# A change to a kernel

A Trainium2 kernel in raw Bass. Each change is traced through the code before it is run; then its result is given, and at the end why.

## The inputs

The reference program's inputs, by name, type and shape:

~~~text
x: float32 [625, 512]
src: int32 [10625]
dst: int32 [10625]
edge_type_3: int32 [10625]
node_type_3: int32 [625]
L0_gnn_W_rel: float32 [3, 512, 512]
L0_gnn_b_rel: float32 [3, 512]
L0_gnn_W_self: float32 [3, 512, 512]
L0_gnn_b_self: float32 [3, 512]
L0_mix_Wqkv: float32 [1536, 512]
L0_mix_temperature: float32 [8, 1, 1]
L0_mix_Wproj: float32 [512, 512]
L0_mix_bproj: float32 [512]
L0_ffn_switch_w: float32 [16, 512]
L0_ffn_switch_b: float32 [16]
L0_ffn_expert_w: float32 [16, 512, 512]
L0_ffn_expert_b: float32 [16, 512]
~~~

## The kernel

This version passes the check below. Parts that the changes do not touch are left out, as marked.

~~~python
import concourse.bass as bass
from concourse import mybir
from contextlib import ExitStack
def gps_layer_kernel(
    nc: bass.Bass,
    x: bass.AP,
    src: bass.AP,
    dst: bass.AP,
    edge_type: bass.AP,
    node_type: bass.AP,
    W_rel: bass.AP,
    b_rel: bass.AP,
# ... lines 13 to 23 left out
):
    F32, F16, I32, U32 = mybir.dt.float32, mybir.dt.float16, mybir.dt.int32, mybir.dt.uint32
# ... lines 26 to 28 left out
    P = 128
    N, D = x.shape
    NE = src.shape[0]
    R = W_rel.shape[0]
    NTY = W_self.shape[0]
    H = temperature.shape[0]
    DH = D // H
    EX = switch_w.shape[0]
    CAP = int(1.2 * N / EX)
    NT = (N + P - 1) // P
    TAIL = N - (NT - 1) * P
    NP = NT * P
    KC = D // P
    HP = D // P
    EPS = 1e-5
    WS = 256.0
    RS = 1.0 / WS
    WIN = 32
# ... lines 47 to 49 left out
    GE = J * P
    NG = -(-NE // GE)
    NG += NG % 2
    EPAD = NG * GE
    EC = 85
    EP = NE // EC
    assert EP * EC == NE and EP <= P and NE + GE <= EPAD
    NOKEY = 5000.0
# ... lines 58 to 64 stand in the diff
            return ctx.enter_context(nc.sbuf_tensor(name, shape, dt))
        def sem(name):
            return ctx.enter_context(nc.semaphore(name))
        NSTAGE, NSPLIT = 3, 4
        x_sb = sb("x_sb", [P, NT, D], F32)
        xs = sb("xs", [P, NT, D], F32)
# ... lines 71 to 75 left out
        early = sb("early", [P, 12288], F32)
        k_sb = early[:, 0:2560].rearrange("p (t d) -> p t d", t=NT)
        v_sb = early[:, 2560:5120].rearrange("p (t d) -> p t d", t=NT)
        q_sb = early[:, 5120:7680].rearrange("p (t d) -> p t d", t=NT)
        qnT = early[:, 7680:10240].rearrange("p (g n) -> p g n", g=HP)
        projT = early[:, 10240:12288].rearrange("p (g n) -> p g n", g=HP)
# ... lines 82 to 112 stand in the diff
        sel_row = sb("sel_row", [P, NTY + 1, P], F16)
        brow = sb("brow", [P, D], F32)
# ... lines 115 to 128 left out
        stats = sb("stats", [P, NT, 6], F32)
        mv = sb("mv", [P, NT, 2], F32)
        sd = sb("sd", [P, 4, NT], F32)
        den = sb("den", [P, 2, NT, H], F32)
# ... lines 133 to 145 stand in the diff
            return [("turn", m, kc) for kc in range(KC)]
        def directs(m):
# ... lines 148 to 150 left out
        def weave(main, between):
            done, mixed = 0, []
            for i, task in enumerate(main):
                upto = -(-len(between) * (i + 1) // len(main))
                mixed += [task] + between[done:upto]
                done = upto
# ... lines 157 to 166 stand in the diff
        TASKS += [("p", g) for g in range(HP)]
        TASKS += weave(tiles("y"), directs("s0"))
# ... lines 169 to 183 stand in the diff
                self.filled, self.act, self.dve = sem(name + "_filled"), sem(name + "_act"), sem(name + "_dve")
            def add(self, task, readers):
                self.first[task] = len(self.readers)
                self.readers.append(readers)
            def bank(self, task):
                return self.banks[self.first[task] % len(self.banks)]
            def count(self, u, reader):
                return sum(reader in r for r in self.readers[:u + 1])
            def wait_filled(self, eng, task):
                eng.wait_ge(self.filled, self.first[task] + 1)
            def wait_act(self, eng, task):
                eng.wait_ge(self.act, self.count(self.first[task], "A"))
            def wait_free(self, eng, task):
                u = self.first[task] - len(self.banks)
                if u >= 0:
                    self.wait_use(eng, u)
            def wait_emptied(self, eng, task):
                self.wait_use(eng, self.first[task])
            def wait_use(self, eng, u):
                if "D" in self.readers[u]:
                    eng.wait_ge(self.dve, self.count(u, "D"))
                else:
                    eng.wait_ge(self.act, self.count(u, "A"))
        tr, mr = Ring(tbank, "turn"), Ring(mbank, "prod")
        MM_READERS = {"k": "A", "q": "A", "v": "D", "r": "AD", "s": "D"}
        for task in TASKS:
# ... lines 210 to 223 stand in the diff
                for t in range(NT):
                    for r in range(NTY):
# ... lines 226 to 229 left out
        place = [(whi[i][:], wlo[i][:]) for i in range(NSPLIT)]
        def kdn(ap):
            return ap.rearrange("p (k n) -> p k n", k=KC)
        for o in (8192, 10240):
            place.append((kdn(early[:, o:o + 1024].bitcast(F16)), kdn(early[:, o + 1024:o + 2048].bitcast(F16))))
# ... lines 235 to 247 stand in the diff
            return ("self", NT - 1, int(m[1])) if m[0] == "s" else ("mm", m, NT - 1)
        BEFORE = {}
# ... lines 250 to 256 left out
        s_const = sem("constants")
        s_edge = sem("edges_in")
        s_step = sem("dve_step")
        s_mv = sem("variance_ready")
        s_sd = sem("deviation_ready")
# ... lines 262 to 272 left out
        s_gk = sem("group_keys_in")
        s_oh = sem("onehots_ready")
# ... lines 275 to 280 stand in the diff
        s_cum = sem("positions_ready")
# ... lines 282 to 297 stand in the diff
        def stage_of(m):
            return stage[MATS.index(m) % NSTAGE]
        def wait_stage(eng, m):
            i = MATS.index(m)
            eng.wait_ge(s_w[i % NSTAGE], 16 * (i // NSTAGE + 1))
# ... lines 303 to 306 left out
        def wait_split(eng, m):
            if ("turn", m, KC - 1) in tr.first:
                tr.wait_emptied(eng, ("turn", m, KC - 1))
            else:
                eng.wait_ge(s_dlo, DIRECT.index(("direct", m, 1)) + 1)
# ... lines 312 to 320 stand in the diff
                if t == NT - 1:
                    sp.wait_ge(s_const, 2)
                sp.dma_start(x_sb[0:rows(t), t, :], x[t * P:t * P + rows(t), :]).then_inc(s_x[t], 16)
# ... lines 324 to 330 left out
            for i, m in enumerate(MATS):
                if i >= NSTAGE:
                    old = MATS[i - NSTAGE]
                    if ("turn", old, KC - 1) in tr.first:
                        tr.wait_filled(sp, ("turn", old, KC - 1))
                    else:
                        sp.wait_ge(s_dlo, DIRECT.index(("direct", old, 1)) + 1)
# ... lines 338 to 346 stand in the diff
            def link(ins):
                steps[0] += 1
                ins.then_inc(s_pool, 1)
                pool.wait_ge(s_pool, steps[0])
            link(nc.gpsimd.memset(ident[:], 0.0))
            nc.gpsimd.affine_select(out=ident[:], in_=ident[:], compare_op=ALU.not_equal, fill=1.0, base=0,
                                    pattern=[[-1, P]], channel_multiplier=1).then_inc(s_const, 1)
            nc.gpsimd.memset(x_sb[:, NT - 1, :], 0.0).then_inc(s_const, 1)
# ... lines 355 to 373 left out
            pool.dma_start(swb[:], switch_b.unsqueeze(0).to_broadcast([P, EX])).then_inc(s_par, 16)
# ... lines 375 to 377 left out
            nc.gpsimd.affine_select(out=sel_rel[:], in_=sel_rel[:], compare_op=ALU.not_equal, fill=WS,
                                    base=-(N - (NT - 1) * P), pattern=[[-1000, R], [1, P]], channel_multiplier=1000)
            nc.gpsimd.affine_select(out=sel_row[:, 0:NTY, :], in_=sel_row[:, 0:NTY, :], compare_op=ALU.not_equal,
                                    fill=WS, base=-R, pattern=[[-1, NTY], [0, P]], channel_multiplier=1)
            nc.gpsimd.affine_select(out=sel_row[:, NTY, :], in_=sel_row[:, NTY, :], compare_op=ALU.not_equal,
# ... lines 383 to 391 stand in the diff
            pool.dma_start(key_dram[1, 0:NE].rearrange(flat, c=EC), ef[0:EP, 3, :]).then_inc(s_kst, 16)
            for k in range(2):
                pool.dma_start(key_dram[k:k + 1, NE:EPAD], padk).then_inc(s_kst, 16)
# ... lines 395 to 399 left out
            with pool.Fori(0, NW) as w:
                start = pool.value_load(limi[0:1, bass.ds(w, 1)], min_val=0, max_val=NE)
# ... lines 402 to 442 stand in the diff
                tr.wait_free(pe, task)
                for i, chunk in enumerate(chunks):
                    last = nc.tensor.transpose(tr.bank(task)[:, i, :], chunk, ident[:])
                last.then_inc(tr.filled, 1)
            def row_chunks(rows_of):
                return [rows_of[:, kc * P:(kc + 1) * P] for kc in range(KC)]
# ... lines 449 to 469 left out
            def self_product(t, r):
                u = mr.first[("self", 0, r)]
                pe.wait_ge(mr.dve, t * NTY + mr.count(u - 3, "D"))
                split_product(mr.bank(("self", 0, r))[:], f"s{r}", bass.ds(t * P, P), sel_row[:, r, :])\
                    .then_inc(mr.filled, 1)
            pe.wait_ge(s_const, 1)
            for task in TASKS:
# ... lines 477 to 497 left out
                elif kind == "kv":
                    mr.wait_free(pe, task)
                    mr.wait_emptied(pe, ("mm", "k", NT - 1))
                    mr.wait_emptied(pe, ("mm", "v", NT - 1))
                    for g in range(HP):
                        c = slice(g * P, (g + 1) * P)
                        for t in range(NT):
                            last = nc.tensor.matmul(mr.bank(task)[:, c], v_sb[:, t, c], k_sb[:, t, c],
                                                    start=(t == 0), stop=(t == NT - 1))
                    last.then_inc(mr.filled, 1)
# ... lines 508 to 517 stand in the diff
                    if i == 0:
                        pe.wait_ge(s_cnt, 1)
                        nc.tensor.matmul(abank[0][:, 0:NW], onesf[:], cnt[:], start=True, stop=True)\
                            .then_inc(s_cntp, 1)
                elif kind == "p":
                    if i == 0:
                        mr.wait_emptied(pe, ("kv",))
                        tr.wait_emptied(pe, ("turn", "p", KC - 1))
# ... lines 526 to 528 left out
                elif kind == "y":
# ... lines 530 to 536 left out
                    for part in (brow_hi, brow_lo):
                        last = nc.tensor.matmul(mr.bank(task)[:], sel_row[:, NTY, :], part[:],
                                                start=False, stop=False, skip_group_check=True)
                    last.then_inc(mr.filled, 1)
                elif kind == "ab":
                    for r in range(NTY):
                        wait_split(pe, f"s{r}")
                    pe.wait_ge(s_lim, 1)
                    ordered = pe.value_load(limi[0:1, NW:NW + 1], min_val=0, max_val=1)
# ... lines 546 to 556 stand in the diff
                                pe.wait_ge(s_abf, pair * 2 + b + 1)
                                for o in range(2):
# ... lines 559 to 567 left out
                elif kind == "sw":
                    tr.wait_free(pe, task)
                    for kc in range(KC):
                        last = nc.tensor.transpose(tr.bank(task)[:, 0, kc * EX:(kc + 1) * EX],
# ... lines 572 to 587 stand in the diff
                elif kind == "lo":
                    tr.wait_emptied(pe, ("lx", i))
                    for kc in range(KC):
                        last = nc.tensor.matmul(abank[0][:, i * EX:(i + 1) * EX], xfT[:, i % 2, kc, :],
# ... lines 592 to 597 stand in the diff
                            last = nc.tensor.matmul(abank[1][:, t * EX:(t + 1) * EX],
# ... lines 599 to 615 stand in the diff
        @block.scalar
        def _(act):
            def flat(bank):
                return bank[:].rearrange("p k n -> p (k n)")
            act.wait_ge(s_mv, 1)
# ... lines 621 to 631 stand in the diff
                    bank = tr.bank(task)
                    if kind == "turn" and task[1] == "p":
                        ins = nc.scalar.activation(projT[:, i, :], flat(bank), ACT.Copy)
                    elif kind == "turn":
                        ins = nc.scalar.activation(hi_of(task[1])[:, i, :], flat(bank), ACT.Copy, scale=WS)
                    elif kind == "x":
                        ins = nc.scalar.activation(xhi[:, :, i * P:(i + 1) * P], bank[:], ACT.Copy)
                    elif kind == "qt":
                        ins = nc.scalar.activation(qnT[:, :, i * P:(i + 1) * P], bank[:], ACT.Copy)
# ... lines 641 to 653 stand in the diff
                        wait_place(act, m)
                        wait_stage(act, m)
# ... lines 656 to 658 left out
                elif kind == "bias":
                    act.wait_ge(s_par, 9 * 16)
                    nc.scalar.activation(brow_hi[:], brow[:], ACT.Copy, scale=WS).then_inc(s_bhi, 1)
                elif kind == "mm" and task[1][0] in "kqr":
                    m = task[1]
                    mr.wait_filled(act, task)
                    if m[0] == "r":
                        nc.scalar.activation(xr[:, 0, int(m[1]) * NT + i, :], mr.bank(task)[:], ACT.Copy,
                                             scale=RS).then_inc(mr.act, 1)
                    else:
                        nc.scalar.activation((k_sb if m == "k" else q_sb)[:, i, :], mr.bank(task)[:], ACT.Relu,
                                             scale=RS * RS).then_inc(mr.act, 1)
                elif kind == "ks":
                    mr.wait_filled(act, task)
                    nc.scalar.activation(ksumB, mr.bank(task)[:], ACT.Copy).then_inc(mr.act, 1)
                elif kind == "p":
                    mr.wait_filled(act, task)
# ... lines 676 to 682 stand in the diff
                        v = abank[b][:, 0:NT * R * WIN].rearrange("p (s r d) -> p s r d", s=NT, r=R)
                        nc.scalar.activation(counts[:, :, :, bass.ds(w * WIN, WIN)], v, ACT.Copy)\
# ... lines 685 to 692 left out
                    with act.Else():
                        with act.Fori(0, NW // 2) as pair:
# ... lines 695 to 703 stand in the diff
                elif kind == "ex" and i == KC - 1:
                    e, u = task[1], ("ex", task[1])
                    if e >= 2:
                        mr.wait_emptied(act, ("ex", e - 2))
# ... lines 708 to 716 stand in the diff
            def link(ins):
                steps[0] += 1
                ins.then_inc(s_step, 1)
                dve.wait_ge(s_step, steps[0])
            V = nc.vector
            def deviation(c, n):
                link(V.reciprocal(sd[:, 2, c:c + n], sd[:, 1, c:c + n]))
                link(V.tensor_tensor(sd[:, 2, c:c + n], sd[:, 2, c:c + n], sd[:, 0, c:c + n], ALU.mult))
                link(V.tensor_tensor(sd[:, 2, c:c + n], sd[:, 2, c:c + n], sd[:, 1, c:c + n], ALU.add))
                link(V.reciprocal(sd[:, 3, c:c + n], sd[:, 2, c:c + n]))
# ... lines 727 to 790 left out
            for task in TASKS:
# ... lines 792 to 851 left out
                elif kind == "ab":
# ... lines 853 to 867 left out
                    with dve.Else():
                        with dve.Fori(0, NW) as w:
                            with dve.Fori(0, NG // 2) as gp:
                                for o in range(2):
                                    dve.wait_ge(s_ohf, w * NG + gp * 2 + o + 1)
                                    kg = gkeys[:, :, bass.ds(gp * 2 + o, 1), :]
                                    onehots(o, w, kg[:, 0], kg[:, 1].rearrange("p w j -> p j w"))
# ... lines 875 to 897 stand in the diff
                                         abank[0][:, 0:NT * EX].rearrange("p (t e) -> p t e", t=NT),
                                         swb[:].unsqueeze(1).to_broadcast([P, NT, EX]), ALU.add))
# ... lines 900 to 905 left out
                    V.tensor_tensor(oh16[:], ie, rt[:, 2, :].unsqueeze(2).to_broadcast([P, NT, EX]),
                                    ALU.is_equal).then_inc(s_oh16, 1)
                    V.tensor_tensor(lg[:, 2, :, :], lg[:, 0, :, :], top, ALU.subtract).then_inc(s_exd, 1)
                elif kind == "route":
# ... lines 910 to 914 left out
                    link(V.tensor_scalar(rt[:, 4, :], rt[:, 3, :], float(CAP), None, ALU.is_lt))
                    link(V.tensor_scalar(rt[:, 5, :], rt[:, 2, :], float(EX), None, ALU.add))
# ... lines 917 to 960 stand in the diff
def kernel(**inputs):
    import numpy as _np
# ... lines 963 to 967 left out
    for name in _INS:
        a = _np.ascontiguousarray(inputs[name])
        arrays[f"in_{name}_dram"] = a
        args.append(nc.dram_tensor(f"in_{name}_dram", a.shape, _mybir.dt.from_np(a.dtype), kind="ExternalInput").ap())
    shape = inputs['x'].shape
    args.append(nc.dram_tensor("out_0_dram", shape, _mybir.dt.float32, kind="ExternalOutput").ap())
# ... lines 974 to 976 left out
~~~

## The check

Each version is built for the chip and then run in the instruction-level simulator with its race detector on. The run must end, and the outputs must be finite and agree with the reference within bounds. A version can fail by a data race, a semaphore race, a deadlock, NaN or inf, wrong values, a read of memory that it has not written, or a refusal by the build. The simulator fills memory that was never written with NaN and refuses most reads of bytes that still belong to an earlier tile.

## Change 1, to the kernel above

~~~diff
--- before.py
+++ after.py
@@ -58,7 +58,9 @@
     CS = 48
     HALF = 64
     NBT = EX // 2
-    OOB = 100000.0
+    EH = EX // 2
+    assert CAP <= CS and EH * CS <= D
+    OOB = 100000
     ctx = ExitStack()
     with ctx:
         def sb(name, shape, dt):
@@ -82,31 +84,30 @@
         onehot_s = early[:, 0:3200].bitcast(F16).rearrange("p (b j n) -> p b j n", b=2, j=J)
         onehot_d = early[:, 3200:3680].bitcast(F16).rearrange("p (b j r d) -> p b j r d", b=2, j=J, r=R)
         bias_tok = early[:, 0:2560].rearrange("p (t d) -> p t d", t=NT)
-        gath = early[:, 2560:5120].rearrange("p (t d) -> p t d", t=NT)
+        xf = early[:, 2560:5120].bitcast(F16).rearrange("p (h t d) -> p h t d", h=2, t=NT)
         xfT = early[:, 5120:6144].rearrange("p (b k n) -> p b k n", b=2, k=KC)
         ylow = early[:, 6144:7168].rearrange("p (b d) -> p b d", b=2)
         yexp = early[:, 7168:8192].rearrange("p (b d) -> p b d", b=2)
         prod = xs[:, 0:2, :]
         Pm = xs[:, 0:HP, :]
         xr = sb("xr", [P, 2, R * NT, D], F16)
-        buf_sb = xr[:].rearrange("p h t d -> p (h t d)")[:, 0:NBT * D * 2].bitcast(F32)\
-            .rearrange("p (i d) -> p i d", i=NBT)
+        slot_of = xr[:].rearrange("p h t d -> p (h t d)")[:, 0:NT * EX * CS].rearrange("p (t s) -> p t s", t=NT)
         at_sb = sb("at_sb", [P, R * NT, NP], F16)
         bT = at_sb[:].rearrange("p t n -> p (t n)")[:, 0:KC * EX * P]\
             .rearrange("p (k e c) -> p k e c", k=KC, e=EX)
         attnT = sb("attnT", [P, HP, P], F32)
         ksumB = xs[:, NT - 1, :]
+        k_sum = xs[:, NT - 2, :]
         pre = at_sb[:].rearrange("p t n -> p (t n)").bitcast(F32)
-        zero = pre[:, 0:D]
-        edges = pre[:, D:D + 4 * EC].bitcast(I32).rearrange("p (a c) -> p a c", a=4)
-        ef = pre[:, D + 4 * EC:D + 8 * EC].rearrange("p (a c) -> p a c", a=4)
-        cmp = pre[:, D + 8 * EC:D + 10 * EC].rearrange("p (a c) -> p a c", a=2)
-        padk = pre[0:1, D + 10 * EC:D + 10 * EC + EPAD - NE]
+        edges = pre[:, 0:4 * EC].bitcast(I32).rearrange("p (a c) -> p a c", a=4)
+        ef = pre[:, 4 * EC:8 * EC].rearrange("p (a c) -> p a c", a=4)
+        cmp = pre[:, 8 * EC:10 * EC].rearrange("p (a c) -> p a c", a=2)
+        padk = pre[0:1, 10 * EC:10 * EC + EPAD - NE]
         ident = sb("ident", [P, P], F32)
         onesf = sb("onesf", [P, P], F32)
         ones16 = sb("ones16", [P, P], F16)
         tri16 = sb("tri16", [P, P], F16)
-        iota_s = sb("iota_s", [P, NP], F16)
+        iota_s = sb("iota_s", [P, EX * CS], F16)
         iota_d = sb("iota_d", [P, R, NP], F16)
         iota_e = sb("iota_e", [P, EX], F32)
         sel_rel = sb("sel_rel", [P, R, P], F16)
@@ -133,13 +134,15 @@
         lg = sb("lg", [P, 4, NT, EX], F32)
         oh16 = sb("oh16", [P, NT, EX], F16)
         rt = sb("rt", [P, 12, NT], F32)
-        slots = sb("slots", [P, 3, NT], I32)
+        slots = sb("slots", [P, 2, NT], I32)
+        token = sb("token", [P, NT, 2], F32)
+        owner = sb("owner", [P, NBT, 2], F32)
+        nobody = sb("nobody", [P, NBT, 2], I32)
         tbank = [ctx.enter_context(nc.psum_tensor(f"tbank{i}", [P, KC, P], F32)) for i in range(3)]
         mbank = [ctx.enter_context(nc.psum_tensor(f"mbank{i}", [P, D], F32)) for i in range(3)]
         abank = [ctx.enter_context(nc.psum_tensor(f"abank{i}", [P, D], F32)) for i in range(2)]
         key_dram = nc.dram_tensor("key_scratch", (2, EPAD), F32, kind="Internal").ap()
-        buf_dram = nc.dram_tensor("buf_scratch", (EX * CS, D), F32, kind="Internal").ap()
-        y_dram = nc.dram_tensor("y_scratch", (EX * CS, D), F32, kind="Internal").ap()
+        owner_dram = nc.dram_tensor("owner_scratch", (NBT * P, 2), F32, kind="Internal").ap()
         EXPERTS = [f"e{e}" for e in range(EX)]
         MATS = ["k", "v", "q", "r0", "p", "r1", "r2", "s0", "s1", "s2"] + EXPERTS
         def turns(m):
@@ -157,10 +160,10 @@
             return mixed
         def expert(e):
             return [("ex", e, kc) for kc in range(KC)]
-        AHEAD = 8
+        AHEAD = 9
         TASKS = turns("k") + tiles("x") + weave(tiles("mm", "k"), turns("v"))
         TASKS += weave(tiles("mm", "v"), turns("q") + [("bias",)])
-        TASKS += [("kv",), ("ks",)]
+        TASKS += [("ks",), ("kv",)]
         TASKS += weave(tiles("mm", "q"), directs("r0") + [("edge",)] + turns("p"))
         TASKS += weave(tiles("mm", "r0"), directs("r1") + tiles("den"))
         TASKS += weave(tiles("mm", "r1"), directs("r2") + tiles("qt") + [("lim",)])
@@ -169,15 +172,28 @@
         TASKS += weave(tiles("mm", "r2"), directs("s1") + directs("s2") + turns("e0") + [("sw",)] + turns("e1"))
         TASKS += turns("e2")
         TASKS += [("ab",)]
-        TASKS += [("agg", 0)] + turns("e3") + [("agg", 1), ("lx", 0)] + turns("e4") + [("agg", 2), ("lo", 0), ("lx", 1)]
-        TASKS += turns("e5")[0:3] + [("agg", 3), ("lo", 1), ("lx", 2)] + turns("e5")[3:4] + turns("e6")[0:2]
-        TASKS += [("agg", 4), ("lo", 2), ("lx", 3)] + turns("e6")[2:4] + [("lo", 3)] + turns("e7")[0:2] + [("lx", 4)]
-        TASKS += [("lo", 4), ("cum",)] + turns("e7")[2:4] + [("route",)]
-        TASKS += [("bt", 0)]
+        AGGPARTS = 5
+        between = [[t] for t in turns("e3") + turns("e4") + turns("e5") + turns("e6")]
+        for t in range(NT):
+            for part in range(AGGPARTS):
+                TASKS += [("agg", t, part)]
+                if part >= 1 and between:
+                    TASKS += between.pop(0)
+                if part == 2 and t >= 1:
+                    TASKS += [("lx", t - 1)]
+                if part == 3 and t >= 1:
+                    TASKS += [("lo", t - 1)]
+        TASKS += turns("e7") + [("lx", NT - 1), ("lo", NT - 1), ("cum",)] + turns("e8") + [("route",)]
+        def dispatch(half):
+            return [("dp", half, part, kc) for kc in range(KC) for part in range(2)]
+        TASKS += dispatch(0)
+        beside = dispatch(1)
         for e in range(EX):
-            if e % 2 == 0 and e // 2 + 1 < NBT:
-                TASKS += [("bt", e // 2 + 1)]
-            TASKS += weave(expert(e), turns(f"e{e + AHEAD}") if e + AHEAD < EX else [])
+            other = turns(f"e{e - 1 + AHEAD}") if 1 <= e <= EX - AHEAD else []
+            if e < 4:
+                other = other + beside[2 * e:2 * e + 2]
+            TASKS += weave(expert(e), other)
+            TASKS += [("base", t) for t in range(NT) if t // 2 + 1 == e]
         class Ring:
             def __init__(self, banks, name):
                 self.banks, self.readers, self.first = banks, [], {}
@@ -210,14 +226,18 @@
             kind = task[0]
             if kind == "turn":
                 tr.add(task, "A" if task[1] == "p" else "AD")
-            elif kind in ("x", "bt"):
+            elif kind == "x":
                 tr.add(task, "AD")
+            elif kind == "dp":
+                tr.add(task, "D" if task[2] else "A")
             elif kind in ("qt", "sw", "lx"):
                 tr.add(task, "A")
             elif kind == "mm":
                 mr.add(task, MM_READERS[task[1][0]])
-            elif kind in ("kv", "y", "agg"):
+            elif kind in ("kv", "y"):
                 mr.add(task, "D")
+            elif kind == "agg" and task[2] == AGGPARTS - 1:
+                mr.add(("agg", task[1]), "D")
             elif kind in ("ks", "p"):
                 mr.add(task, "A")
             elif kind == "ab":
@@ -235,13 +255,15 @@
         place.append((kdn(xhi[:].rearrange("p k n -> p (k n)")[:, 0:KC * D]),
                       kdn(xlo[:].rearrange("p k n -> p (k n)")[:, 0:KC * D])))
         xr_flat = xr[:].rearrange("p h t d -> p (h t d)")
-        behind = NBT * D * 2
-        place.append((kdn(xr_flat[:, behind:behind + KC * D]), kdn(xr_flat[:, behind + KC * D:behind + 2 * KC * D])))
+        for i in range(2):
+            o = NT * EX * CS + i * 2 * KC * D
+            place.append((kdn(xr_flat[:, o:o + KC * D]), kdn(xr_flat[:, o + KC * D:o + 2 * KC * D])))
         PLACE = {"k": 0, "v": 1, "q": 2, "r0": 3, "r1": 0, "r2": 1, "s0": 2, "s1": 3, "s2": 4,
-                 "e0": 5, "e1": 0, "e2": 1, "e3": 2, "e4": 3, "e5": 4, "e6": 6, "e7": 7}
+                 "e0": 5, "e1": 0, "e2": 1, "e3": 2, "e4": 3, "e5": 4, "e6": 6, "e7": 7, "e8": 8}
         for e in range(AHEAD, EX):
             PLACE[f"e{e}"] = PLACE[f"e{e - AHEAD}"]
-        FREED = {4: ("y", NT - 1), 5: ("y", NT - 1), 6: ("self", NT - 1, NTY - 1), 7: ("agg", NT - 1)}
+        FREED = {4: ("y", NT - 1), 5: ("y", NT - 1), 6: ("self", NT - 1, NTY - 1), 7: ("agg", NT - 1),
+                 8: ("agg", NT - 1)}
         def last_use(m):
             if m[0] == "e":
                 return ("ex", int(m[1:]))
@@ -275,6 +297,7 @@
         s_ohf = sem("onehots_free")
         s_ab = sem("window_summed")
         s_abf = sem("window_bank_free")
+        s_ksum = sem("keys_summed")
         s_qn = sem("queries_scaled")
         s_lgp = sem("logits_ready")
         s_oh16 = sem("routes_ready")
@@ -282,16 +305,18 @@
         s_exd = sem("logits_shifted")
         s_exp = sem("exp_ready")
         s_slot = sem("slots_ready")
-        s_zero = sem("buffers_zeroed")
-        s_scat = sem("tokens_scattered")
-        s_buf = sem("buffers_in")
+        s_xhi = sem("tokens_hi")
+        s_xlo = sem("tokens_lo")
+        s_sel = sem("slot_onehots_ready")
+        s_init = sem("owners_cleared")
+        s_scat = sem("owners_scattered")
+        s_own = sem("owners_in")
         s_bt = sem("token_bias_in")
-        s_yst = [sem(f"expert_out{i}") for i in range(2)]
-        s_g = sem("tokens_gathered")
-        s_fin = sem("result_ready")
+        s_base = sem("base_ready")
+        s_add = [sem(f"results_added{i}") for i in range(2)]
+        s_scaled = sem("results_scaled")
         s_out = sem("stored")
         s_pool = sem("pool_step")
-        N_CONST = 6
         block = ctx.enter_context(nc.Block())
         def rows(t):
             return TAIL if t == NT - 1 else P
@@ -312,9 +337,11 @@
         def wait_place(eng, m):
             if BEFORE[m] is not None:
                 mr.wait_filled(eng, BEFORE[m])
-        def store_expert(eng, e):
-            mr.wait_emptied(eng, ("ex", e))
-            eng.dma_start(y_dram[e * CS:(e + 1) * CS, :], yexp[0:CS, e % 2, :]).then_inc(s_yst[e % 2], 16)
+        def slots_in(task):
+            return tr.bank(task)[:].rearrange("p k n -> p (k n)")[:, 0:EH * CS]
+        def dispatched(task):
+            _, half, part, kc = task
+            return bT[:, kc, half * EH:(half + 1) * EH, part * HALF:part * HALF + CS]
         @block.sync
         def _(sp):
             for t in range(NT):
@@ -338,9 +365,11 @@
                 sp.dma_start(stage_of(m)[:], source[m].rearrange("(k p) n -> p k n", p=P))\
                   .then_inc(s_w[i % NSTAGE], 16)
             for t in range(NT):
-                sp.wait_ge(s_fin, t + 1)
-                sp.dma_start(out[t * P:t * P + rows(t), :], gath[0:rows(t), t, :]).then_inc(s_out, 16)
+                sp.wait_ge(s_base, t + 1)
+                sp.dma_start(out[t * P:t * P + rows(t), :], x_sb[0:rows(t), t, :]).then_inc(s_out, 16)
             sp.wait_ge(s_out, 16 * NT)
+            for i in range(2):
+                sp.wait_ge(s_add[i], 16 * NBT // 2)
         @block.gpsimd
         def _(pool):
             steps = [0]
@@ -383,9 +412,18 @@
                                     fill=RS, base=-R - NTY, pattern=[[0, P]], channel_multiplier=1)
             nc.gpsimd.memset(attnT[:], 0.0)
             nc.gpsimd.memset(onesf[:], 1.0).then_inc(s_const, 1)
-            nc.gpsimd.iota(iota_s[:], [[1, NP]], base=0, channel_multiplier=0, allow_small_or_imprecise_dtypes=True)
+            nc.gpsimd.iota(iota_s[:], [[1, EX * CS]], base=0, channel_multiplier=0, allow_small_or_imprecise_dtypes=True)
             nc.gpsimd.iota(iota_d[:], [[NP, R], [1, NP]], base=0, channel_multiplier=0,
                            allow_small_or_imprecise_dtypes=True).then_inc(s_const, 1)
+            for t in range(1, NT):
+                mr.wait_emptied(pool, ("mm", "k", t))
+                link(nc.gpsimd.tensor_tensor(k_sum, k_sb[:, 0, :] if t == 1 else k_sum, k_sb[:, t, :], ALU.add))
+            pool.sem_inc(s_ksum, 1)
+            nc.gpsimd.iota(iota_e[:], [[1, EX]], base=-EX, channel_multiplier=0,
+                           allow_small_or_imprecise_dtypes=True)
+            link(nc.gpsimd.memset(ones16[:], 1.0))
+            nc.gpsimd.affine_select(out=tri16[:], in_=ones16[:], compare_op=ALU.is_gt, fill=0.0, base=0,
+                                    pattern=[[1, P]], channel_multiplier=-1).then_inc(s_const, 1)
             link(nc.gpsimd.memset(padk, NOKEY))
             pool.wait_ge(s_ekey, 1)
             pool.dma_start(key_dram[0, 0:NE].rearrange(flat, c=EC), ef[0:EP, 0, :]).then_inc(s_kst, 16)
@@ -402,41 +440,38 @@
                 pool.dma_start(wkeys[:, bass.ds(w, 1), :, :].rearrange("p w k j -> p (w k) j"),
                                key_dram[:, bass.ds(start, GE)].rearrange("k (p j) -> p k j", j=J))\
                     .then_inc(s_wk, 16)
-            nc.gpsimd.iota(iota_e[:], [[1, EX]], base=-EX, channel_multiplier=0,
-                           allow_small_or_imprecise_dtypes=True)
-            link(nc.gpsimd.memset(ones16[:], 1.0))
-            nc.gpsimd.affine_select(out=tri16[:], in_=ones16[:], compare_op=ALU.is_gt, fill=0.0, base=0,
-                                    pattern=[[1, P]], channel_multiplier=-1)
-            nc.gpsimd.memset(zero, 0.0).then_inc(s_const, 1)
-            pool.wait_ge(s_const, 5)
-            for i in range(EX * CS // P):
-                pool.dma_start(buf_dram[i * P:(i + 1) * P, :], zero).then_inc(s_zero, 16)
-            mr.wait_emptied(pool, ("agg", NT - 1))
-            nc.gpsimd.memset(buf_sb[:], 0.0).then_inc(s_const, 1)
-            pool.wait_ge(s_zero, 16 * (EX * CS // P))
+            nc.gpsimd.memset(nobody[:], OOB).then_inc(s_const, 1)
+            nc.gpsimd.iota(token[:, :, 0].bitcast(I32), [[P, NT]], base=0, channel_multiplier=1)\
+                .then_inc(s_const, 1)
+            pool.wait_ge(s_const, 7)
+            pool.dma_start(owner_dram.rearrange("(i p) c -> p i c", p=P), nobody[:].bitcast(F32))\
+                .then_inc(s_init, 16)
+            pool.wait_ge(s_init, 16)
             pool.wait_ge(s_slot, 1)
             for t in range(NT):
                 n = rows(t)
-                pool.indirect_dma_start(buf_dram, bass.IndirectOffsetOnAxis(ap=slots[0:n, 0, t:t + 1].bitcast(U32), axis=0),
-                                        xs[0:n, t, :], None, bounds_check=EX * CS - 1, oob_is_err=False)\
+                pool.indirect_dma_start(bias_tok[0:n, t, :], None, expert_b,
+                                        bass.IndirectOffsetOnAxis(ap=slots[0:n, 1, t:t + 1].bitcast(U32), axis=0),
+                                        bounds_check=EX - 1, oob_is_err=False).then_inc(s_bt, 16)
+            for t in range(NT):
+                n = rows(t)
+                pool.indirect_dma_start(owner_dram, bass.IndirectOffsetOnAxis(ap=slots[0:n, 0, t:t + 1].bitcast(U32), axis=0),
+                                        token[0:n, t, :], None, bounds_check=NBT * P - 1, oob_is_err=False)\
                     .then_inc(s_scat, 16)
             pool.wait_ge(s_scat, 16 * NT)
-            pool.wait_ge(s_const, N_CONST)
-            bv = buf_dram.rearrange("(i two c) d -> two c i d", two=2, c=CS)
-            for h in range(2):
-                pool.dma_start(buf_sb[h * HALF:h * HALF + CS, :, :], bv[h]).then_inc(s_buf, 16)
-            for t in range(NT):
-                n = rows(t)
-                pool.indirect_dma_start(bias_tok[0:n, t, :], None, expert_b,
-                                        bass.IndirectOffsetOnAxis(ap=slots[0:n, 2, t:t + 1].bitcast(U32), axis=0),
-                                        bounds_check=EX - 1, oob_is_err=False).then_inc(s_bt, 16)
-            for i in range(2):
-                pool.wait_ge(s_yst[i], 16 * EX // 2)
-            for t in range(NT):
-                n = rows(t)
-                pool.indirect_dma_start(gath[0:n, t, :], None, y_dram,
-                                        bass.IndirectOffsetOnAxis(ap=slots[0:n, 1, t:t + 1].bitcast(U32), axis=0),
-                                        bounds_check=EX * CS - 1, oob_is_err=False).then_inc(s_g, 16)
+            pool.dma_start(owner[:], owner_dram.rearrange("(i p) c -> p i c", p=P)).then_inc(s_own, 16)
+            pool.wait_ge(s_own, 16)
+            for i in range(NBT):
+                mr.wait_emptied(pool, ("ex", 2 * i + 1))
+                mine = yexp[0:HALF + CS, i % 2, :]
+                nc.gpsimd.tensor_scalar(mine, mine, owner[0:HALF + CS, i, 1:2], None, ALU.mult)\
+                    .then_inc(s_scaled, 1)
+                if i == 0:
+                    pool.wait_ge(s_out, 16 * NT)
+                pool.wait_ge(s_scaled, i + 1)
+                pool.indirect_dma_start(out, bass.IndirectOffsetOnAxis(
+                    ap=owner[0:HALF + CS, i, 0:1].bitcast(U32), axis=0), mine, None, bounds_check=N - 1,
+                    oob_is_err=False, compute_op=ALU.add).then_inc(s_add[i % 2], 16)
         @block.tensor
         def _(pe):
             def turn(task, chunks):
@@ -508,10 +543,9 @@
                 elif kind == "ks":
                     pe.wait_ge(s_const, 3)
                     mr.wait_free(pe, task)
-                    for t in range(NT):
-                        last = nc.tensor.matmul(mr.bank(task)[:], onesf[:], k_sb[:, t, :],
-                                                start=(t == 0), stop=(t == NT - 1))
-                    last.then_inc(mr.filled, 1)
+                    pe.wait_ge(s_ksum, 1)
+                    nc.tensor.matmul(mr.bank(task)[:], onesf[:], k_sum, start=True, stop=True)\
+                        .then_inc(mr.filled, 1)
                 elif kind == "qt":
                     pe.wait_ge(s_qn, i + 1)
                     turn(task, row_chunks(q_sb[:, i, :]))
@@ -546,11 +580,11 @@
                     with pe.If(ordered > 0):
                         with pe.Fori(0, NT) as t:
                             for i in range(WT):
+                                if i < NTY:
+                                    self_product(t, i)
                                 pe.wait_ge(s_abf, t * WT + i + 1)
                                 pe.wait_ge(s_oh, t * WT + i + 1)
                                 window(abank[i % 2], i % 2, True).then_inc(s_ohf, 1)
-                                if i < NTY:
-                                    self_product(t, i)
                     with pe.Else():
                         with pe.Fori(0, NW // 2) as pair:
                             for b in range(2):
@@ -572,16 +606,19 @@
                                                    sw_sb[:, kc * P:(kc + 1) * P], ident[0:EX, 0:EX])
                     last.then_inc(tr.filled, 1)
                 elif kind == "agg":
-                    if i == 0:
+                    u, t, count = task[0:2], task[1], R * NT // AGGPARTS
+                    if t == 0 and i == 0:
                         mr.wait_emptied(pe, ("mm", f"r{R - 1}", NT - 1))
                         pe.wait_ge(s_abf, NW + 2)
-                    mr.wait_free(pe, task)
-                    for n in range(R * NT):
+                    if i == 0:
+                        mr.wait_free(pe, u)
+                    for n in range(i * count, (i + 1) * count):
                         for part in range(2):
-                            last = nc.tensor.matmul(mr.bank(task)[:], at_sb[:, n, i * P:(i + 1) * P],
+                            last = nc.tensor.matmul(mr.bank(u)[:], at_sb[:, n, t * P:(t + 1) * P],
                                                     xr[:, part, n, :], start=(n == 0 and part == 0),
                                                     stop=(n == R * NT - 1 and part == 1))
-                    last.then_inc(mr.filled, 1)
+                    if i == AGGPARTS - 1:
+                        last.then_inc(mr.filled, 1)
                 elif kind == "lx":
                     pe.wait_ge(s_ln, NT + i + 1)
                     turn(task, row_chunks(xs[:, i, :]))
@@ -592,6 +629,7 @@
                                                 swT[:, kc, :], start=(kc == 0), stop=(kc == KC - 1))
                     last.then_inc(s_lgp, 1)
                 elif kind == "cum":
+                    pe.wait_ge(s_const, 5)
                     pe.wait_ge(s_oh16, 1)
                     for t in range(NT):
                         for o in range(t + 1):
@@ -599,17 +637,27 @@
                                                     tri16[:] if o == t else ones16[:], oh16[:, o, :],
                                                     start=(o == 0), stop=(o == t))
                     last.then_inc(s_cum, 1)
-                elif kind == "bt":
-                    pe.wait_ge(s_buf, 32)
-                    turn(task, row_chunks(buf_sb[:, i, :]))
+                elif kind == "dp":
+                    _, half, part, kc = task
+                    pe.wait_ge(s_xlo if part else s_xhi, NT)
+                    pe.wait_ge(s_sel, NT)
+                    tr.wait_free(pe, task)
+                    for t in range(NT):
+                        n = rows(t)
+                        last = nc.tensor.matmul(slots_in(task), xf[0:n, part, t, kc * P:(kc + 1) * P],
+                                                slot_of[0:n, t, half * EH * CS:(half + 1) * EH * CS],
+                                                start=(t == 0), stop=(t == NT - 1))
+                    last.then_inc(tr.filled, 1)
                 elif kind == "ex":
                     e, u = task[1], ("ex", task[1])
                     if i == 0:
-                        tr.wait_emptied(pe, ("bt", e // 2))
+                        if e % EH == 0:
+                            for part in range(2):
+                                tr.wait_emptied(pe, ("dp", e // EH, part, KC - 1))
                         wait_split(pe, f"e{e}")
                         mr.wait_free(pe, u)
                     for n, w in enumerate((hi_of(f"e{e}"), lo_of(f"e{e}"))):
-                        last = nc.tensor.matmul(mr.bank(u)[:], bT[:, i, e, :], w[:, i, :],
+                        last = nc.tensor.matmul(mr.bank(u)[0:HALF + CS, :], bT[:, i, e, 0:HALF + CS], w[:, i, :],
                                                 start=(i == 0 and n == 0), stop=(i == KC - 1 and n == 1))
                     if i == KC - 1:
                         last.then_inc(mr.filled, 1)
@@ -621,11 +669,9 @@
             nc.scalar.activation(sd[:, 1, :], sd[:, 0, :], ACT.Sqrt).then_inc(s_sd, 1)
             for task in TASKS:
                 kind, i = task[0], task[-1]
-                if kind in ("turn", "x", "qt", "sw", "lx", "bt"):
+                if kind in ("turn", "x", "qt", "sw", "lx"):
                     if kind == "turn" and i == 0 and task[1] != "p":
                         wait_place(act, task[1])
-                    if kind == "bt" and i == 0:
-                        mr.wait_emptied(act, ("agg", NT - 1))
                     if kind == "lx" and i >= 2:
                         act.wait_ge(s_lgp, i - 1)
                     tr.wait_filled(act, task)
@@ -641,13 +687,17 @@
                     elif kind == "sw":
                         ins = nc.scalar.activation(swT[:].rearrange("p k e -> p (k e)"), bank[:, 0, 0:KC * EX],
                                                    ACT.Copy)
-                    elif kind == "lx":
+                    else:
                         ins = nc.scalar.activation(xfT[:, i % 2, :, :], bank[:], ACT.Copy)
-                    else:
-                        ins = nc.scalar.activation(bT[:, :, 2 * i:2 * i + 2, 0:HALF],
-                                                   bank[:].rearrange("p k (e c) -> p k e c", e=2),
-                                                   ACT.Copy, scale=WS)
                     ins.then_inc(tr.act, 1)
+                    if kind == "lx":
+                        nc.scalar.activation(xf[:, 0, i, :], xs[:, i, :], ACT.Copy, scale=WS).then_inc(s_xhi, 1)
+                elif kind == "dp" and task[2] == 0:
+                    if task[1:] == (0, 0, 0):
+                        mr.wait_emptied(act, ("agg", NT - 1))
+                    tr.wait_filled(act, task)
+                    nc.scalar.activation(dispatched(task), slots_in(task).rearrange("p (e c) -> p e c", e=EH),
+                                         ACT.Copy).then_inc(tr.act, 1)
                 elif kind == "direct":
                     m = task[1]
                     if i == 0:
@@ -676,7 +726,6 @@
                     nc.scalar.activation(Pm[:, i, :], mr.bank(task)[:], ACT.Copy).then_inc(mr.act, 1)
                 elif kind == "ab":
                     act.sem_inc(s_abf, 2)
-                    act.wait_ge(s_zero, 16 * (EX * CS // P))
                     act.wait_ge(s_kst, 64)
                     counts = at_sb[:].rearrange("p (r s) n -> p s r n", s=NT)
                     def empty_window(w, b):
@@ -695,9 +744,10 @@
                             for b in range(2):
                                 act.wait_ge(s_ohf, (pair * 2 + b + 1) * NG + 2)
                                 empty_window(pair * 2 + b, b)
-                elif kind == "agg":
-                    act.wait_ge(s_mv, i + 2)
-                    nc.scalar.activation(sd[:, 1, i:i + 1], sd[:, 0, i:i + 1], ACT.Sqrt).then_inc(s_sd, 1)
+                elif kind == "agg" and i == AGGPARTS - 1:
+                    t = task[1]
+                    act.wait_ge(s_mv, t + 2)
+                    nc.scalar.activation(sd[:, 1, t:t + 1], sd[:, 0, t:t + 1], ACT.Sqrt).then_inc(s_sd, 1)
                 elif kind == "route":
                     act.wait_ge(s_exd, 1)
                     nc.scalar.activation(lg[:, 3, :, :], lg[:, 2, :, :], ACT.Exp).then_inc(s_exp, 1)
@@ -708,9 +758,6 @@
                     mr.wait_filled(act, u)
                     nc.scalar.activation(ylow[0:CS, e % 2, :], mr.bank(u)[HALF:HALF + CS, :], ACT.Copy,
                                          scale=RS * RS).then_inc(mr.act, 1)
-                    if e >= 1:
-                        store_expert(act, e - 1)
-            store_expert(act, EX - 1)
         @block.vector
         def _(dve):
             steps = [0]
@@ -875,23 +922,28 @@
                         with dve.Fori(0, NT) as t:
                             for r in range(NTY):
                                 self_term(t, r)
-                elif kind == "agg":
-                    if i == 0:
+                elif kind == "agg" and i == AGGPARTS - 1:
+                    u, t = task[0:2], task[1]
+                    if t == 0:
                         mr.wait_emptied(dve, ("self", NT - 1, NTY - 1))
-                    mr.wait_filled(dve, task)
-                    V.scalar_tensor_tensor(out=xs[:, i, :], in0=mr.bank(task)[:], scalar=RS, in1=xs[:, i, :],
+                    mr.wait_filled(dve, u)
+                    V.scalar_tensor_tensor(out=xs[:, t, :], in0=mr.bank(u)[:], scalar=RS, in1=xs[:, t, :],
                                            op0=ALU.mult, op1=ALU.add).then_inc(mr.dve, 1)
-                    mr.wait_emptied(dve, task)
-                    link(V.scalar_tensor_tensor(out=x_sb[:, i, :], in0=xs[:, i, :], scalar=0.0,
-                                                in1=x_sb[:, i, :], op0=ALU.max, op1=ALU.add))
-                    link(V.bn_stats(stats[:, i, :], x_sb[:, i, :]))
-                    link(V.bn_aggr(mv[:, i, :], stats[:, i, :]))
-                    V.tensor_scalar(sd[:, 0, i:i + 1], mv[:, i, 1:2], EPS, None, ALU.add).then_inc(s_mv, 1)
-                    dve.wait_ge(s_sd, i + 2)
-                    deviation(i, 1)
-                    link(V.tensor_scalar(sd[:, 3, i:i + 1], sd[:, 3, i:i + 1], 2.0, None, ALU.mult))
-                    V.tensor_scalar(xs[:, i, :], x_sb[:, i, :], mv[:, i, 0:1], sd[:, 3, i:i + 1],
+                    mr.wait_emptied(dve, u)
+                    link(V.scalar_tensor_tensor(out=x_sb[:, t, :], in0=xs[:, t, :], scalar=0.0,
+                                                in1=x_sb[:, t, :], op0=ALU.max, op1=ALU.add))
+                    link(V.bn_stats(stats[:, t, :], x_sb[:, t, :]))
+                    link(V.bn_aggr(mv[:, t, :], stats[:, t, :]))
+                    V.tensor_scalar(sd[:, 0, t:t + 1], mv[:, t, 1:2], EPS, None, ALU.add).then_inc(s_mv, 1)
+                    dve.wait_ge(s_sd, t + 2)
+                    deviation(t, 1)
+                    link(V.tensor_scalar(sd[:, 3, t:t + 1], sd[:, 3, t:t + 1], 2.0, None, ALU.mult))
+                    V.tensor_scalar(xs[:, t, :], x_sb[:, t, :], mv[:, t, 0:1], sd[:, 3, t:t + 1],
                                     ALU.subtract, ALU.mult).then_inc(s_ln, 1)
+                elif kind == "lx":
+                    dve.wait_ge(s_xhi, i + 1)
+                    V.scalar_tensor_tensor(out=xf[:, 1, i, :], in0=xs[:, i, :], scalar=WS, in1=xf[:, 0, i, :],
+                                           op0=ALU.mult, op1=ALU.subtract).then_inc(s_xlo, 1)
                 elif kind == "cum":
                     dve.wait_ge(s_lgp, NT)
                     link(V.tensor_tensor(lg[:, 0, :, :],
@@ -917,44 +969,44 @@
                     link(V.tensor_scalar(rt[:, 6, :], rt[:, 3, :], float(CAP - 1), None, ALU.min))
                     link(V.scalar_tensor_tensor(out=rt[:, 7, :], in0=rt[:, 5, :], scalar=float(CS),
                                                 in1=rt[:, 6, :], op0=ALU.mult, op1=ALU.add))
-                    link(V.tensor_scalar(rt[:, 8, :], rt[:, 4, :], -OOB, OOB, ALU.mult, ALU.add))
+                    link(V.tensor_scalar(rt[:, 8, :], rt[:, 4, :], -float(OOB), float(OOB), ALU.mult, ALU.add))
                     link(V.tensor_tensor(rt[:, 9, :], rt[:, 8, :], rt[:, 7, :], ALU.add))
-                    V.tensor_copy(slots[:, 1, :], rt[:, 7, :])
-                    V.tensor_copy(slots[:, 2, :], rt[:, 5, :])
-                    V.tensor_copy(slots[:, 0, :], rt[:, 9, :]).then_inc(s_slot, 1)
+                    mr.wait_emptied(dve, ("agg", NT - 1))
+                    for t in range(NT):
+                        V.tensor_scalar(slot_of[:, t, :], iota_s[:], rt[:, 9, t:t + 1], None, ALU.is_equal)\
+                            .then_inc(s_sel, 1)
                     dve.wait_ge(s_exp, 1)
                     link(V.tensor_reduce(rt[:, 10, :], lg[:, 3, :, :], AX.X, ALU.add))
                     link(V.reciprocal(rt[:, 11, :], rt[:, 10, :]))
+                    dve.wait_ge(s_const, 7)
+                    V.tensor_copy(token[:, :, 1], rt[:, 11, :])
+                    link(V.scalar_tensor_tensor(out=rt[:, 7, :], in0=rt[:, 5, :], scalar=float(HALF),
+                                                in1=rt[:, 6, :], op0=ALU.mult, op1=ALU.add))
+                    V.tensor_copy(slots[:, 1, :], rt[:, 5, :])
+                    V.tensor_tensor(slots[:, 0, :], rt[:, 7, :], rt[:, 8, :], ALU.add).then_inc(s_slot, 1)
                     link(V.tensor_tensor(rt[:, 0, :], rt[:, 11, :], rt[:, 4, :], ALU.mult))
                     link(V.tensor_tensor(rt[:, 1, :], rt[:, 11, :], rt[:, 0, :], ALU.subtract))
-                    for t in range(NT):
-                        link(V.scalar_tensor_tensor(out=x_sb[:, t, :], in0=xs[:, t, :], scalar=rt[:, 1, t:t + 1],
-                                                    in1=x_sb[:, t, :], op0=ALU.mult, op1=ALU.add))
-                elif kind == "bt":
-                    tr.wait_act(dve, task)
-                    for h in range(2):
-                        last = V.scalar_tensor_tensor(
-                            out=bT[:, :, 2 * i + h, HALF:P], in0=tr.bank(task)[:, :, h * HALF:(h + 1) * HALF],
-                            scalar=WS, in1=bT[:, :, 2 * i + h, 0:HALF], op0=ALU.mult, op1=ALU.subtract)
-                    last.then_inc(tr.dve, 1)
+                elif kind == "dp" and task[2] == 1:
+                    tr.wait_filled(dve, task)
+                    V.tensor_copy(dispatched(task), slots_in(task).rearrange("p (e c) -> p e c", e=EH))\
+                        .then_inc(tr.dve, 1)
+                elif kind == "base":
+                    link(V.scalar_tensor_tensor(out=x_sb[:, i, :], in0=xs[:, i, :], scalar=rt[:, 1, i:i + 1],
+                                                in1=x_sb[:, i, :], op0=ALU.mult, op1=ALU.add))
+                    if i == 0:
+                        dve.wait_ge(s_bt, 16 * NT)
+                    n = rows(i)
+                    V.scalar_tensor_tensor(out=x_sb[0:n, i, :], in0=bias_tok[0:n, i, :], scalar=rt[0:n, 0, i:i + 1],
+                                           in1=x_sb[0:n, i, :], op0=ALU.mult, op1=ALU.add).then_inc(s_base, 1)
                 elif kind == "ex" and i == KC - 1:
                     e, u = task[1], ("ex", task[1])
-                    if e >= 2:
-                        dve.wait_ge(s_yst[e % 2], 16 * (e // 2))
+                    at = (e % 2) * HALF
+                    if e % 2 == 0 and e >= 4:
+                        dve.wait_ge(s_add[e // 2 % 2], 16 * (e // 4))
                     mr.wait_act(dve, u)
-                    V.scalar_tensor_tensor(out=yexp[0:CS, e % 2, :], in0=mr.bank(u)[0:CS, :], scalar=RS * RS,
-                                           in1=ylow[0:CS, e % 2, :], op0=ALU.mult, op1=ALU.add)\
+                    V.scalar_tensor_tensor(out=yexp[at:at + CS, e // 2 % 2, :], in0=mr.bank(u)[0:CS, :],
+                                           scalar=RS * RS, in1=ylow[0:CS, e % 2, :], op0=ALU.mult, op1=ALU.add)\
                         .then_inc(mr.dve, 1)
-            dve.wait_ge(s_bt, 16 * NT)
-            for t in range(NT):
-                n = rows(t)
-                link(V.scalar_tensor_tensor(out=x_sb[0:n, t, :], in0=bias_tok[0:n, t, :], scalar=rt[0:n, 0, t:t + 1],
-                                            in1=x_sb[0:n, t, :], op0=ALU.mult, op1=ALU.add))
-            dve.wait_ge(s_g, 16 * NT)
-            for t in range(NT):
-                n = rows(t)
-                V.scalar_tensor_tensor(out=gath[0:n, t, :], in0=gath[0:n, t, :], scalar=rt[0:n, 0, t:t + 1],
-                                       in1=x_sb[0:n, t, :], op0=ALU.mult, op1=ALU.add).then_inc(s_fin, 1)
 _INS = ['x', 'src', 'dst', 'edge_type_3', 'node_type_3', 'L0_gnn_W_rel', 'L0_gnn_b_rel', 'L0_gnn_W_self',
         'L0_gnn_b_self', 'L0_mix_Wqkv', 'L0_mix_temperature', 'L0_mix_Wproj', 'L0_mix_bproj', 'L0_ffn_switch_w',
         'L0_ffn_switch_b', 'L0_ffn_expert_w', 'L0_ffn_expert_b']
~~~

### Trace

1. Hunks in order.
- OOB becomes an int; EH and an assert appear.
- Views: `xf` (early 2560:5120, F16), `slot_of` in `xr`, `k_sum` in `xs[:, NT-2]`; `zero` goes, the edge views move down; `iota_s` becomes EX*CS wide.
- New `token`, `owner`, `nobody`, `owner_dram`; `buf_dram` and `y_dram` go.
- Task order: AHEAD 9, ks before kv, agg in five parts, `dp` tasks, `base` tasks. Ring readers for dp and agg. Places 7 and 8.
- Semaphores: s_ksum, s_xhi, s_xlo, s_sel, s_init, s_own, s_base, s_add[2], s_scaled.
- SP stores `x_sb`, then waits for s_add. Pool sums k, clears and scatters owners, scales expert rows and adds them into `out`.
- PE: ks on k_sum, self_product before window, split agg, dp matmuls, 112-column experts.
- ACT: xf high half, dp copies; the s_zero wait and the expert stores go. DVE: xf low half, slot one-hots, token, base, yexp at partition 0 or 64.

2. Sizes. 2560 = NT*D with D=512 gives NT=5, KC=HP=4, NP=640. `turns("e8")` needs EX>8; the places fit EX=16, so EH=8, NBT=8, EX*CS=768, EH*CS=384 <= 512. `xr` has 2*15*512=15360 F16 with R=3. `slot_of` takes 3840, place 7 takes 3840:7936, place 8 takes 7936:12032. All fit. `bT` takes 8192 of 9600. `xf` is 5120 F16 in 2560 words. R*NT=15 over AGGPARTS=5 is 3 per part, exact. New SBUF is about 0.4 KiB; the full total cannot be formed.

3. `iota_s` is now 768 wide. Does `onehots`, with onehot_s n=640, slice it? That body is left out, so a width mismatch there can be neither shown nor excluded. F16 is exact up to 767.

4. Constants. Increments on s_const now: ident 1, x_sb 2, onesf 3, iota_d 4, tri16 5, nobody 6, token 7. ks waits 3, cum waits 5, Pool and DVE wait 7. iota_e precedes tri16. The removed s_zero wait also ordered iota_e for DVE. It is now issued before the key stores, with linked Pool operations after it, and ACT's `act.wait_ge(s_kst, 64)` precedes ab, on which DVE's later work depends.

5. Removed zero wait and at_sb. ACT overwrites `at_sb` with counts. The old zero source is gone; ef and padk are read by four DMAs, 64 on s_kst. Covered.

6. k_sum. Pool waits for ("mm","k",t) emptied for t=1..4; tile 0 is covered by ACT's count. Each add is linked, then `sem_inc(s_ksum)`. Does xs[3] still have a reader? PE does all x transposes before mm k. Pm[:,3] shares these bytes, but ACT writes it only after p is filled, later on PE than the ks matmul. Fine. Nothing printed ahead on Pool waits for ks.

7. agg. Part 0 calls wait_free and part 4 increments filled; between them only turns, lx and lo run, none in the mr ring. 20 openings hold the 16 turns. DVE at lx t-1 waits s_xhi; ACT needs the PE transpose, PE needs s_ln NT+t, which DVE gave in agg t-1. No cycle.

8. self_product before window: it needs the self term three uses back. DVE's ordered loop is left out, but that term belongs to t-1, whose windows PE has passed already. The first trip needs only earlier mm r2 uses.

9. dp. Operands are xf[0:n, 128 columns] and slot_of[0:n, 384], output [128,384] in one bank. PE waits s_xhi or s_xlo at 5 and s_sel at 5. DVE writes slot_of after agg 4 is emptied, so xr is free. Ring: part 0 is read by ACT, part 1 by DVE; wait_use picks the matching counter. ACT waits for agg 4 before writing bT; DVE has consumed agg 4 itself. For half 1, `beside[2*e:2*e+2]` with e=0..3 places all eight before e=8, where PE waits for them.

10. Unwritten bT columns 48:64 are fed to the experts. Counts covered all of at_sb, so they are finite, and land in output rows 48:64, which nobody reads. Each dp sum picks one F16 value, so the copy is exact, with WS already in xf; ACT and DVE apply RS*RS.

11. yexp rows 48:64 are read by Pool in `mine = yexp[0:HALF+CS, i % 2, :]`. Never written as yexp? Early 7168:7680 was q_sb tile 4 and 7680:8192 was qnT, both filled on 128 partitions. Finite. Their owner scale is int 100000 read as float, a tiny denormal, and their index 100000 exceeds N-1, so the write is dropped.

12. Owner map. Slot = e*64+rank; "(i p)" gives i=e//2, p=(e%2)*64+rank, matching `at`. Dropped tokens get +100000 > 1023. token column 0 is p+128t; column 1 is the gate rt 11. base adds xs*rt1 and bias*rt0, as before.

13. Could the tail hang? DVE at e=4 waits s_add[0]>=16; Pool i=0 waits s_out=80; the SP stores follow all weight loads, the last (e15) waiting for turn e12's last chunk to be filled. e12 is woven into expert(4): turn 3 comes after ex(4,3) on PE. Its bank is freed by turn 0 of e12, which DVE empties before blocking at ex(4,3), and PE does not need DVE's ex 4. So SP loads e15, stores, Pool adds, DVE goes on. base tiles 0..4 run at e=1..3, before the wait. s_bt comes from gathers that Pool issues earlier. It resolves with no slack.

14. s_add values: e=6 waits add[1]>=16, e=8 add[0]>=32, e=14 add[1]>=48; the end is 64 each. DMA i=2 is issued after ex 5 is emptied, after add[0]>=16, so no two in flight share a semaphore.

15. Accumulating DMA. The Trainium skill says that accumulate is only for GpSimd DMAs, that indices in one DMA must be unique, and that an accumulate beside another access of the same bytes loses data. The base stores are waited by s_out=80. Adds i and i+1 may overlap, but each token has one slot, so rows differ. Before the change several scatters to one DRAM tensor were also in flight.

16. Places. e9..e15 reuse e0..e6 after ("ex", e-9) is filled; turns e9 run at e=1. e8 waits for agg 4. Engine operands: DVE reads PSUM 0:48 and SBUF 0:48 and writes from 64, a legal start; Pool touches only SBUF; PE writes mbank[0:112], whose rows 64:112 ACT reads.

17. Weighing. No printed line gives a fault. The riskiest access is the add into `out` over the base rows, closed by `pool.wait_ge(s_out, 16 * NT)`. What remains is the left-out use of `iota_s` and how the builder and race detector take overlapping indirect adds. The forecast is a pass.

Verdict before the run: it passes the check (chance of passing: 73 in 100).

### Result

The version passed the check.

## Why change 1 passed

A near version failed with a semaphore race:

~~~text
SemaphoreRace: DVE (I-3959) waits for semaphore $152 results_added >= 16, which can be met by Pool (I-266) (incremented it to 16) and also by Pool (I-272) (incremented it to 32): on hardware the wait may pass after either.
~~~

From that version to this one:

~~~diff
--- before.py
+++ after.py
@@ -314,5 +314,5 @@
         s_bt = sem("token_bias_in")
         s_base = sem("base_ready")
-        s_add = sem("results_added")
+        s_add = [sem(f"results_added{i}") for i in range(2)]
         s_scaled = sem("results_scaled")
         s_out = sem("stored")
@@ -369,5 +369,6 @@
                 sp.dma_start(out[t * P:t * P + rows(t), :], x_sb[0:rows(t), t, :]).then_inc(s_out, 16)
             sp.wait_ge(s_out, 16 * NT)
-            sp.wait_ge(s_add, 16 * NBT)
+            for i in range(2):
+                sp.wait_ge(s_add[i], 16 * NBT // 2)
         @block.gpsimd
         def _(pool):
@@ -471,5 +472,5 @@
                 pool.indirect_dma_start(out, bass.IndirectOffsetOnAxis(
                     ap=owner[0:HALF + CS, i, 0:1].bitcast(U32), axis=0), mine, None, bounds_check=N - 1,
-                    oob_is_err=False, compute_op=ALU.add).then_inc(s_add, 16)
+                    oob_is_err=False, compute_op=ALU.add).then_inc(s_add[i % 2], 16)
         @block.tensor
         def _(pe):
@@ -1002,5 +1003,5 @@
                     at = (e % 2) * HALF
                     if e % 2 == 0 and e >= 4:
-                        dve.wait_ge(s_add, 16 * (e // 2 - 1))
+                        dve.wait_ge(s_add[e // 2 % 2], 16 * (e // 4))
                     mr.wait_act(dve, u)
                     V.scalar_tensor_tensor(out=yexp[at:at + CS, e // 2 % 2, :], in0=mr.bank(u)[0:CS, :],
~~~

The easiest place to break is the reuse of `yexp`: DVE may overwrite half 0 at e=4 only once the accumulating DMA of pair 0 has finished reading it. Between adds Pool waits for the next pair of experts to be emptied and for `s_scaled`, but never for `s_add`, so the DMAs for i=0 and i=1 can be in flight together.

In the near version both increment one `s_add`, and DVE at e=4 waits for 16*(4//2-1) = 16. The message says exactly this: the wait at 16 can be met by either of two Pool increments, to 16 and to 32. These are likely the adds of i=0 and i=1.

Here `.then_inc(s_add[i % 2], 16)` and `dve.wait_ge(s_add[e // 2 % 2], 16 * (e // 4))` split them. The add i=2 reuses `s_add[0]`, but Pool issues it after ("ex", 5) is emptied, and DVE empties that only after passing `s_add[0]` >= 16 at e=4. So each semaphore has at most one add in flight, up to e=14, which waits for 48 on `s_add[1]`.

The deciding rule comes from the message. The DMA page agrees: two DMAs in flight that share a semaphore can fill each other's count.

The trace in hindsight. The forecast was right. Step 14 decided it: its values 16, 32, 48 and 64 recount correctly, and "no two in flight share a semaphore" is the property whose loss the near version reports. Step 13 supports it, since e12's last chunk does follow ex(4,3) on PE and needs only DVE's turn 0.



Step 17 named the add into `out` as the riskiest access, while the near version broke at the `yexp` reuse that step 14 had already closed. Steps 3 and 8 rested on left-out lines, the body of `onehots` and DVE's ordered loop. The pass settles both for the checker, along with the doubt about overlapping indirect adds; it settles nothing about a chip.

To carry over. When a double-buffered store is waited for by count while the next store may already be in flight, check that each increment the wait does not count is ordered after that wait or after the increments it counts; a semaphore for each buffer helps to get that order.
